# A change to a kernel

A Trainium2 kernel in raw Bass. Each change is traced through the code before it is run; then its result is given, and at the end why.

## The inputs

From the reference program:

~~~python
kernel_name = 'mk_dlrm_tower_d1_rec_r8_d8a952'
~~~

The reference program's inputs, by name, type and shape:

~~~text
r_dense_features: float32 [512, 128]
ids: int32 [512, 26]
tbl_0: float32 [1250, 128]
tbl_1: float32 [12500, 128]
tbl_2: float32 [12500, 128]
tbl_3: float32 [1000, 128]
tbl_4: float32 [1250, 128]
tbl_5: float32 [1250, 128]
tbl_6: float32 [1250, 128]
tbl_7: float32 [1250, 128]
tbl_8: float32 [125000, 128]
tbl_9: float32 [12500, 128]
tbl_10: float32 [1250, 128]
tbl_11: float32 [1250, 128]
tbl_12: float32 [12500, 128]
tbl_13: float32 [1250, 128]
tbl_14: float32 [12500, 128]
tbl_15: float32 [1000, 128]
tbl_16: float32 [1000, 128]
tbl_17: float32 [12500, 128]
tbl_18: float32 [12500, 128]
tbl_19: float32 [1000, 128]
tbl_20: float32 [12500, 128]
tbl_21: float32 [1250, 128]
tbl_22: float32 [1000, 128]
tbl_23: float32 [1250, 128]
tbl_24: float32 [1250, 128]
tbl_25: float32 [1250, 128]
W_top1: float32 [607, 512]
b_top1: float32 [512]
W_top2: float32 [512, 256]
b_top2: float32 [256]
W_top3: float32 [256, 1]
~~~

## The kernel

This version passes the check below.

~~~python
import numpy as np
import concourse.bass as bass
from concourse import mybir
from contextlib import ExitStack
TABLE_ROWS = [1250, 12500, 12500, 1000, 1250, 1250, 1250, 1250, 125000, 12500, 1250, 1250, 12500, 1250, 12500,
              1000, 1000, 12500, 12500, 1000, 12500, 1250, 1000, 1250, 1250, 1250]
TABLES = len(TABLE_ROWS)
FEATS = TABLES + 1
DIM = 128
BATCH = 512
ROWS = 128
TILES = BATCH // ROWS
H1, H2 = 512, 256
PAIRS = FEATS * (FEATS - 1) // 2
LOOKED_UP = [3, 15, 16, 19, 22, 0, 4, 5]
GATHERED = [n for n in range(TABLES) if n not in LOOKED_UP]
NL, NGA = len(LOOKED_UP), len(GATHERED)
GROUP = 4
DENSE_GROUP = 3
DENSE = NL + GROUP * DENSE_GROUP
ORDER = [n + 1 for n in LOOKED_UP + GATHERED]
ORDER.insert(DENSE, 0)
SHIFTS = FEATS // 2
CHUNKS = 3
CHUNK_F = FEATS // CHUNKS
CHUNK = CHUNK_F * SHIFTS
LP = 125
LP_MAIN = 120
def pair_rows():
    iu, ju = np.triu_indices(FEATS, k=1)
    row = {(int(a), int(b)): n for n, (a, b) in enumerate(zip(iu, ju))}
    rows = []
    for f in range(FEATS):
        for k in range(1, SHIFTS + 1):
            a, b = ORDER[f], ORDER[(f + k) % FEATS]
            rows.append(row[min(a, b), max(a, b)])
    return rows
def build(nc, dense, ids_gather, ids_lookup, tables, w_dense, w_pairs, b1, w2, b2, w3, out):
    fp32 = mybir.dt.float32
    fp32r = mybir.dt.float32r
    i32 = mybir.dt.int32
    ALU = mybir.AluOpType
    ACT = mybir.ActivationFunctionType
    Q = 32
    QUADS = ROWS // Q
    FIRST = NL
    GROUPS = [list(range(g, min(g + GROUP, FEATS - 1))) for g in range(FIRST, FEATS - 1, GROUP)] + [[FEATS - 1]]
    NG = len(GROUPS)
    BY_ACT, BY_DVE = [0, 1, 4], [2, 3, 5]
    assert sorted(BY_ACT + BY_DVE) == list(range(NG)) and DENSE_GROUP in BY_DVE
    TBUF = 4
    PBUF = 3
    KW = 2
    WARM_UP = 14
    NBUF = 3
    ACT_CHUNKS = 2
    WHERE_FIRST = {0: -1, 1: -1, 2: 0, 3: 1, 4: 2, 5: 3}
    WHERE = {0: -1, 1: 1, 2: 2, 3: 3, 4: 4, 5: 4}
    AHEAD = 2
    AFTER = [min(g + 1, NL - 2) for g in range(NG)] + [NL - 2, NL - 1]
    K1 = H1 // 128
    WRAPPED = FEATS + SHIFTS
    TRANSPOSED = [(0, CHUNK_F + SHIFTS), (CHUNK_F + SHIFTS, FEATS), (FEATS, WRAPPED)]
    COUNTS = [TABLE_ROWS[n] // LP for n in LOOKED_UP]
    CMAX = max(COUNTS)
    assert all(c * LP == TABLE_ROWS[n] for c, n in zip(COUNTS, LOOKED_UP))
    ctx = ExitStack()
    with ctx:
        def sb(name, shape, dt=fp32):
            return ctx.enter_context(nc.sbuf_tensor(name, shape, dt))
        def ps(name, shape, dt=fp32):
            return ctx.enter_context(nc.psum_tensor(name, shape, dt))
        def sem(name):
            return ctx.enter_context(nc.semaphore(name))
        zeros = sb("zeros", [128, 512], mybir.dt.bfloat16)
        identity = sb("identity", [128, 128])
        row_of = {c: sb(f"row_of{c}", [LP, c]) for c in sorted(set(COUNTS))}
        ids_now = sb("ids_now", [ROWS, 2, NGA], i32)
        w_dense_2 = sb("w_dense_2", [DIM, 2, H1])
        w_dense_sum = sb("w_dense_sum", [DIM, H1])
        w_pairs_sb = sb("w_pairs_sb", [CHUNK + 1, CHUNKS, H1])
        w2_sb = sb("w2_sb", [128, K1, H2])
        b2_sb = sb("b2_sb", [ROWS, H2])
        w3_sb = sb("w3_sb", [ROWS, H2])
        ids_wide = sb("ids_wide", [LP, NL, BATCH], i32)
        table = [sb(f"table{i}", [LP, CMAX, DIM]) for i in range(TBUF)]
        table_high = [sb(f"table_high{i}", [LP, CMAX, DIM], fp32r) for i in range(PBUF)]
        table_low = [sb(f"table_low{i}", [LP, CMAX, DIM], fp32r) for i in range(PBUF)]
        one_hot = [sb(f"one_hot{i}", [LP, CMAX, BATCH], fp32r) for i in range(NBUF)]
        distance = sb("distance", [LP, ACT_CHUNKS, BATCH])
        ones_row = sb("ones_row", [1, ROWS])
        one = sb("one", [LP, 1])
        looked_up = sb("looked_up", [DIM, NL, BATCH])
        rows = sb("rows", [ROWS, FEATS - FIRST, DIM])
        cols = sb("cols", [DIM, FEATS, ROWS])
        inter = sb("inter", [ROWS, WRAPPED * 32])
        packed = sb("packed", [ROWS, PAIRS])
        pairs = sb("pairs", [CHUNK + 1, CHUNKS, ROWS])
        h1_cols = sb("h1_cols", [128, K1, ROWS])
        h2 = sb("h2", [ROWS, H2])
        h2_w3 = sb("h2_w3", [ROWS, H2])
        y = sb("y", [ROWS, 1])
        ps_cols = [ps(f"ps_cols{i}", [DIM, GROUP, ROWS]) for i in range(2)]
        ps_gram = ps("ps_gram", [128, 2, 512])
        bank = [ps(f"bank{i}", [128, 512]) for i in range(4)]
        ps_lookup = bank[0:2]
        ps_h1 = [bank[n][:, 0:ROWS] for n in range(K1)]
        ps_pairs = [bank[K1 - 1][0:CHUNK, 0:ROWS], ps_gram[0:CHUNK, 0, 0:ROWS], ps_gram[0:CHUNK, 1, 0:ROWS]]
        ps_h2 = bank[0][:, 0:H2]
        ps_pairs_last = [ps_cols[0][0:CHUNK, 0, :]] + ps_pairs[1:]
        ps_h2_last = ps_cols[1].rearrange("p g n -> p (g n)")[:, 0:H2]
        ids_loaded = [sem(f"ids_loaded{i}") for i in range(2)]
        ids_wide_loaded = [sem(f"ids_wide_loaded{i}") for i in range(NL)]
        table_loaded = [sem(f"table_loaded{i}") for i in range(NL)]
        weights_loaded = sem("weights_loaded")
        dense_loaded = sem("dense_loaded")
        group_gathered = [sem(f"group_gathered{g}") for g in range(NG)]
        groups_begun = sem("groups_begun")
        zeros_ready = sem("zeros_ready")
        identity_zeroed = sem("identity_zeroed")
        identity_ready = sem("identity_ready")
        row_of_ready = sem("row_of_ready")
        ones_ready = sem("ones_ready")
        gram_pads_ready = sem("gram_pads_ready")
        w_dense_ready = sem("w_dense_ready")
        high_ready = sem("high_ready")
        low_ready = sem("low_ready")
        one_hot_by_dve = sem("one_hot_by_dve")
        one_hots_by_act = sem("one_hots_by_act")
        distance_ready = sem("distance_ready")
        one_ready = sem("one_ready")
        lookup_summed = sem("lookup_summed")
        lookup_copied = sem("lookup_copied")
        group_transposed = sem("group_transposed")
        cols_by_dve = sem("cols_by_dve")
        cols_by_act = sem("cols_by_act")
        looked_up_in_cols = sem("looked_up_in_cols")
        dense_multiplied = sem("dense_multiplied")
        gram_ready = sem("gram_ready")
        inter_ready = sem("inter_ready")
        packed_ready = sem("packed_ready")
        pairs_transposed = sem("pairs_transposed")
        pairs_ready = sem("pairs_ready")
        h1_summed = sem("h1_summed")
        h1_ready = sem("h1_ready")
        h2_summed = sem("h2_summed")
        h2_biased = sem("h2_biased")
        y_ready = sem("y_ready")
        y_free = sem("y_free")
        out_stored = sem("out_stored")
        inter_at = inter[:, 0:1]
        def inter_pairs(c):
            return bass.AP(inter_at.tensor, inter_at.offset + 32 + 33 * CHUNK_F * c,
                           [list(inter_at.ap[0]), [33, CHUNK_F], [32, SHIFTS]])
        block = ctx.enter_context(nc.Block())
        @block.sync
        def _(sp):
            def load_ids(t):
                sp.dma_start(ids_now[:, t % 2, :], ids_gather[t * ROWS:(t + 1) * ROWS, :])\
                  .then_inc(ids_loaded[t % 2], 16)
            def load_dense(t):
                sp.dma_start(rows[:, DENSE - FIRST, :], dense[t * ROWS:(t + 1) * ROWS, :]).then_inc(dense_loaded, 16)
            def store(t):
                sp.wait_ge(y_ready, t + 1)
                sp.dma_start(out[t * ROWS:(t + 1) * ROWS, :], y[:, :]).then_inc(out_stored, 16)
                sp.wait_ge(out_stored, 16 * (t + 1))
                sp.sem_inc(y_free, 1)
            load_ids(0)
            for i in range(NL):
                c = COUNTS[i]
                if i >= TBUF:
                    sp.wait_ge(low_ready, i - TBUF + 1)
                sp.dma_start(ids_wide[:, i, :], ids_lookup[i:i + 1, :].to_broadcast([LP, BATCH]))\
                  .then_inc(ids_wide_loaded[i], 16)
                sp.dma_start(table[i % TBUF][0:LP_MAIN, 0:c, :],
                             tables[LOOKED_UP[i]][0:c * LP_MAIN, :].rearrange("(p c) d -> p c d", c=c))\
                  .then_inc(table_loaded[i], 16)
                sp.dma_start(table[i % TBUF][LP_MAIN:LP, 0:c, :],
                             tables[LOOKED_UP[i]][c * LP_MAIN:, :].rearrange("(p c) d -> p c d", c=c))\
                  .then_inc(table_loaded[i], 16)
                if i == 0:
                    load_ids(1)
                    load_dense(0)
            sp.dma_start(w_dense_2[:, :, :], w_dense.rearrange("(a p) n -> p a n", a=2)).then_inc(weights_loaded, 16)
            sp.dma_start(w_pairs_sb[0:CHUNK, :, :],
                         w_pairs.rearrange("(c p) n -> p c n", c=CHUNKS)).then_inc(weights_loaded, 16)
            sp.dma_start(w_pairs_sb[CHUNK:CHUNK + 1, CHUNKS - 1, :],
                         b1.rearrange("(a n) -> a n", a=1)).then_inc(weights_loaded, 16)
            sp.dma_start(w2_sb[:, :, :], w2.rearrange("(c p) n -> p c n", c=K1)).then_inc(weights_loaded, 16)
            sp.dma_start(b2_sb[:, :], b2.rearrange("(a n) -> a n", a=1).to_broadcast([ROWS, H2]))\
              .then_inc(weights_loaded, 16)
            sp.dma_start(w3_sb[:, :], w3.rearrange("n a -> a n").to_broadcast([ROWS, H2]))\
              .then_inc(weights_loaded, 16)
            sp.sem_inc(y_free, 1)
            for t in range(TILES):
                if t + 2 < TILES:
                    sp.wait_ge(group_transposed, NG + NG * (t + 1))
                    load_ids(t + 2)
                if t + 1 < TILES:
                    sp.wait_ge(group_transposed, NG + NG * t + DENSE_GROUP + 1)
                    load_dense(t + 1)
                if t > 0:
                    store(t - 1)
            store(TILES - 1)
        @block.gpsimd
        def _(pool):
            nc.gpsimd.memset(identity[:, :], 0.0).then_inc(identity_zeroed, 1)
            pool.wait_ge(identity_zeroed, 1)
            nc.gpsimd.affine_select(out=identity[:, :], in_=identity[:, :], compare_op=ALU.not_equal, fill=1.0,
                                    base=0, pattern=[[-1, 128]], channel_multiplier=1).then_inc(identity_ready, 1)
            for c, t in row_of.items():
                nc.gpsimd.iota(t[:, :], pattern=[[1, c]], base=0, channel_multiplier=c,
                               allow_small_or_imprecise_dtypes=True).then_inc(row_of_ready, 1)
            with pool.Fori(0, TILES // 2) as turn:
                for half in range(2):
                    t = turn * 2 + half
                    pool.wait_ge(ids_loaded[half], 16 * (turn + 1))
                    pool.sem_inc(groups_begun, 1)
                    for g, feats in enumerate(GROUPS):
                        pool.wait_ge(group_transposed, NG * t + g + 1)
                        pool.sem_inc(groups_begun, 1)
                        for f in feats:
                            if f == DENSE:
                                continue
                            n = f - FIRST - (f > DENSE)
                            nc.gpsimd.indirect_dma_start(
                                out=rows[:, f - FIRST, :], out_offset=None, in_=tables[GATHERED[n]][:, :],
                                in_offset=bass.IndirectOffsetOnAxis(ap=ids_now[:, half, n:n + 1], axis=0),
                            ).then_inc(group_gathered[g], 16)
        @block.tensor
        def _(pe):
            def keep_warm(n):
                for _ in range(n):
                    nc.tensor.matmul(bank[K1 - 1][:, :], zeros[:, 0:128], zeros[:, :], start=True, stop=True)
            def look_up(i):
                pe.wait_ge(high_ready, i + 1)
                pe.wait_ge(low_ready, i + 1)
                if i >= 2:
                    pe.wait_ge(lookup_copied, i - 1)
                for c in range(COUNTS[i]):
                    if c < COUNTS[i] - ACT_CHUNKS:
                        pe.wait_ge(one_hot_by_dve, sum(COUNTS[:i]) - i * ACT_CHUNKS + c + 1)
                    else:
                        pe.wait_ge(one_hots_by_act, i + 1)
                    for part in (table_high, table_low):
                        last = nc.tensor.matmul(ps_lookup[i % 2][:, :], part[i % PBUF][:, c, :], one_hot[i % NBUF][:, c, :],
                                                start=c == 0 and part is table_high,
                                                stop=c == COUNTS[i] - 1 and part is table_low)
                last.then_inc(lookup_summed, 1)
            def transpose_group(g, t):
                feats = GROUPS[g]
                if g == DENSE_GROUP:
                    pe.wait_ge(dense_loaded, 16 * (t + 1))
                    pe.wait_ge(group_gathered[g], 16 * (len(feats) - 1) * (t + 1))
                else:
                    pe.wait_ge(group_gathered[g], 16 * len(feats) * (t + 1))
                if g >= 2 or not isinstance(t, int) or t > 0:
                    before, tile = (g - 2, t) if g >= 2 else (max(x for x in range(NG) if x % 2 == g), t - 1)
                    copied, groups = (cols_by_act, BY_ACT) if before in BY_ACT else (cols_by_dve, BY_DVE)
                    pe.wait_ge(copied, len(groups) * tile + groups.index(before) + 1)
                for i, f in enumerate(feats):
                    last = nc.tensor.transpose(ps_cols[g % 2][:, i, :], rows[:, f - FIRST, :], identity[:, :])
                last.then_inc(group_transposed, 1)
            def gram(t):
                pe.wait_ge(cols_by_dve, len(BY_DVE) * (t + 1))
                pe.wait_ge(cols_by_act, len(BY_ACT) * (t + 1))
                pe.wait_ge(looked_up_in_cols, t + 2)
                for q in range(Q):
                    at = q % (Q // 2) * FEATS
                    for j in range(QUADS):
                        p = Q * j + q
                        last = nc.tensor.matmul(ps_gram[32 * j:32 * j + FEATS, q // (Q // 2), at:at + FEATS],
                                                cols[:, :, p], cols[:, :, p], start=True, stop=True,
                                                tile_position=(0, 32 * j))
                last.then_inc(gram_ready, 1)
            def layers(t, fill, last_tile=False):
                def transpose_pairs(c):
                    pe.wait_ge(packed_ready, CHUNKS * t + c + 1)
                    nc.tensor.transpose((ps_pairs_last if last_tile else ps_pairs)[c], packed[:, CHUNK * c:CHUNK * (c + 1)],
                                        identity[:, :]).then_inc(pairs_transposed, 1)
                def layer1_dense(n):
                    return nc.tensor.matmul(ps_h1[n], w_dense_sum[:, 128 * n:128 * (n + 1)], cols[:, DENSE, :],
                                            start=True, stop=False)
                def layer1(c, n):
                    k = CHUNK + (c == CHUNKS - 1)
                    return nc.tensor.matmul(ps_h1[n], w_pairs_sb[0:k, c, 128 * n:128 * (n + 1)], pairs[0:k, c, :],
                                            start=False, stop=c == CHUNKS - 1)
                pe.wait_ge(h2_biased, t + 1)
                for n in range(K1 - 1):
                    layer1_dense(n)
                if last_tile:
                    layer1_dense(K1 - 1)
                    nc.tensor.matmul(ps_h2_last, ones_row[:, :], b2_sb[0:1, :], start=True, stop=False)
                fill(0)
                transpose_pairs(0)
                fill(1)
                pe.wait_ge(pairs_ready, CHUNKS * t + 1)
                if not last_tile:
                    layer1_dense(K1 - 1).then_inc(dense_multiplied, 1)
                for n in range(K1):
                    layer1(0, n)
                    if n == 0:
                        transpose_pairs(1)
                        transpose_pairs(2)
                for c in range(1, CHUNKS):
                    pe.wait_ge(pairs_ready, CHUNKS * t + c + 1)
                    for n in range(K1):
                        last = layer1(c, n)
                        if c == CHUNKS - 1:
                            last.then_inc(h1_summed, 1)
                    if c == 1:
                        fill(2)
                fill(3)
                for n in range(K1):
                    pe.wait_ge(h1_ready, K1 * t + n + 1)
                    last = nc.tensor.matmul(ps_h2_last if last_tile else ps_h2, h1_cols[:, n, :], w2_sb[:, n, :],
                                            start=n == 0 and not last_tile, stop=n == K1 - 1)
                last.then_inc(h2_summed, 1)
                fill(4)
            pe.wait_ge(zeros_ready, 2)
            keep_warm(WARM_UP)
            pe.wait_ge(identity_ready, 1)
            pe.sem_inc(group_transposed, NG)
            for n in range(NL):
                look_up(n)
                for k in range(NG + AHEAD):
                    if AFTER[k] == n:
                        transpose_group(k % NG, k // NG)
            pe.wait_ge(gram_pads_ready, 1)
            pe.wait_ge(w_dense_ready, 1)
            def transpose_at(n, t, where):
                for g in where:
                    if where[g] == n:
                        transpose_group(g, t + 1)
                        if n == 4:
                            keep_warm(2)
                if n == 0 and where is WHERE:
                    keep_warm(KW)
            gram(0)
            pe.wait_ge(lookup_copied, NL)
            layers(0, lambda n: transpose_at(n, 0, WHERE_FIRST))
            with pe.Fori(1, TILES - 1) as t:
                transpose_at(-1, t, WHERE)
                gram(t)
                layers(t, lambda n: transpose_at(n, t, WHERE))
            gram(TILES - 1)
            layers(TILES - 1, lambda n: None, last_tile=True)
        @block.scalar
        def _(act):
            def copy_group(g, t):
                act.wait_ge(group_transposed, NG * (t + 1) + g + 1)
                nc.scalar.activation(cols[:, GROUPS[g][0]:GROUPS[g][-1] + 1, :],
                                     ps_cols[g % 2][:, 0:len(GROUPS[g]), :], ACT.Copy).then_inc(cols_by_act, 1)
            def copy_lookup(i):
                act.wait_ge(lookup_summed, i + 1)
                nc.scalar.activation(looked_up[:, i, :], ps_lookup[i % 2][:, :], ACT.Copy).then_inc(lookup_copied, 1)
            def measure_distance(i):
                first = COUNTS[i] - ACT_CHUNKS
                act.wait_ge(ids_wide_loaded[i], 16)
                if i == 0:
                    act.wait_ge(row_of_ready, len(row_of))
                else:
                    act.wait_ge(one_hots_by_act, i)
                for n in range(ACT_CHUNKS):
                    nc.scalar.activation(distance[:, n, :], ids_wide[:, i, :], ACT.Square, scale=-1.0,
                                         bias=row_of[COUNTS[i]][:, first + n:first + n + 1])\
                      .then_inc(distance_ready, 1)
            def one_hots_by_distance(i):
                if i == 0:
                    act.wait_ge(one_ready, 1)
                if i >= NBUF:
                    act.wait_ge(lookup_summed, i - NBUF + 1)
                act.wait_ge(distance_ready, (i + 1) * ACT_CHUNKS)
                nc.scalar.activation(one_hot[i % NBUF][:, COUNTS[i] - ACT_CHUNKS:COUNTS[i], :], distance[:, :, :],
                                     ACT.Relu, scale=-1.0, bias=one[:, :]).then_inc(one_hots_by_act, 1)
            def place_looked_up(t):
                at = t * ROWS
                src = looked_up[:, :, bass.ds(at, ROWS)] if not isinstance(t, int) else looked_up[:, :, at:at + ROWS]
                nc.scalar.activation(cols[:, 0:NL, :], src, ACT.Copy).then_inc(looked_up_in_cols, 1)
            def layers(t, fill, last_tile=False):
                def pack(c):
                    act.wait_ge(inter_ready, len(TRANSPOSED) * t + (1 if c == 0 else len(TRANSPOSED)))
                    nc.scalar.activation(packed[:, CHUNK * c:CHUNK * (c + 1)].rearrange("p (f k) -> p f k", k=SHIFTS),
                                         inter_pairs(c), ACT.Copy).then_inc(packed_ready, 1)
                def copy_pairs(c):
                    act.wait_ge(pairs_transposed, CHUNKS * t + c + 1)
                    nc.scalar.activation(pairs[0:CHUNK, c, :], (ps_pairs_last if last_tile else ps_pairs)[c], ACT.Copy).then_inc(pairs_ready, 1)
                pack(0)
                fill(0)
                copy_pairs(0)
                pack(1)
                pack(2)
                fill(1)
                copy_pairs(1)
                copy_pairs(2)
                fill(2)
                for n in range(K1):
                    act.wait_ge(h1_summed, K1 * t + n + 1)
                    nc.scalar.activation(h1_cols[:, n, :], ps_h1[n], ACT.Relu).then_inc(h1_ready, 1)
                fill(3)
                fill(4)
            for n in range(NL + 2):
                if n < NL:
                    measure_distance(n)
                    act.wait_ge(table_loaded[n], 32)
                    if n >= PBUF:
                        act.wait_ge(lookup_summed, n - PBUF + 1)
                    nc.scalar.activation(table_high[n % PBUF][:, 0:COUNTS[n], :], table[n % TBUF][:, 0:COUNTS[n], :],
                                         ACT.Copy).then_inc(high_ready, 1)
                if n >= 2:
                    for g in BY_ACT:
                        if AFTER[g] == n - 2:
                            copy_group(g, 0)
                    if n - 2 == NL - 1:
                        act.wait_ge(lookup_copied, NL - 1)
                        nc.scalar.activation(cols[:, 0:NL - 1, :], looked_up[:, 0:NL - 1, 0:ROWS], ACT.Copy)\
                          .then_inc(looked_up_in_cols, 1)
                        act.wait_ge(lookup_summed, NL)
                        nc.scalar.activation(cols[:, NL - 1, :], ps_lookup[(NL - 1) % 2][:, 0:ROWS], ACT.Copy)\
                          .then_inc(looked_up_in_cols, 1)
                    copy_lookup(n - 2)
                if n < NL:
                    one_hots_by_distance(n)
            act.wait_ge(ones_ready, 1)
            def fill(n, t, where):
                if n == 2:
                    place_looked_up(t + 1)
                for g in BY_ACT:
                    if where.get(g) == n:
                        copy_group(g, t + 1)
            def tile(t, where):
                act.wait_ge(gram_ready, t + 1)
                fill(-1, t, where)
                layers(t, lambda n: fill(n, t, where))
            tile(0, WHERE_FIRST)
            with act.Fori(1, TILES - 1) as t:
                tile(t, WHERE)
            layers(TILES - 1, lambda n: None, last_tile=True)
        @block.vector
        def _(dve):
            def copy_group(g, t):
                dve.wait_ge(group_transposed, NG * (t + 1) + g + 1)
                nc.vector.tensor_copy(cols[:, GROUPS[g][0]:GROUPS[g][-1] + 1, :],
                                      ps_cols[g % 2][:, 0:len(GROUPS[g]), :]).then_inc(cols_by_dve, 1)
            def prepare_lookup(i):
                c = COUNTS[i]
                dve.wait_ge(ids_wide_loaded[i], 16)
                if i >= NBUF:
                    dve.wait_ge(lookup_summed, i - NBUF + 1)
                for n in range(c - ACT_CHUNKS):
                    nc.vector.tensor_scalar(one_hot[i % NBUF][:, n, :], ids_wide[:, i, :], row_of[c][:, n:n + 1], None,
                                            ALU.is_equal).then_inc(one_hot_by_dve, 1)
                    if n == c - ACT_CHUNKS - 1:
                        dve.wait_ge(high_ready, i + 1)
                        nc.vector.tensor_tensor(table_low[i % PBUF][:, 0:c, :], table[i % TBUF][:, 0:c, :],
                                                table_high[i % PBUF][:, 0:c, :].bitcast(fp32), ALU.subtract)\
                          .then_inc(low_ready, 1)
            def to_pairs(t):
                dve.wait_ge(gram_ready, t + 1)
                grams = ps_gram[:, :, 0:Q // 2 * FEATS].rearrange("p h (q m) -> p m h q", m=FEATS)
                for first, end in TRANSPOSED:
                    m, n = first % FEATS, end - first
                    nc.vector.transpose(
                        inter[:, 32 * first:32 * end].rearrange("p (m h f) -> p m h f", h=2, f=Q // 2),
                        grams[:, m:m + n, :, :]).then_inc(inter_ready, 1)
            def finish(t, last_tile=False):
                dve.wait_ge(h2_summed, t + 1)
                if not last_tile:
                    nc.vector.tensor_tensor(h2[:, :], ps_h2, b2_sb[:, :], ALU.add).then_inc(h2_biased, 1)
                    dve.wait_ge(h2_biased, t + 2)
                dve.wait_ge(y_free, t + 1)
                nc.vector.scalar_tensor_tensor(out=h2_w3[:, :], in0=ps_h2_last if last_tile else h2[:, :], scalar=0.0,
                                               in1=w3_sb[:, :], op0=ALU.max, op1=ALU.mult,
                                               accum_out=y[:, :]).then_inc(y_ready, 1)
            dve.sem_inc(h2_biased, 1)
            nc.vector.memset(zeros[:, :], 0.0).then_inc(zeros_ready, 1)
            nc.vector.memset(ones_row[:, :], 1.0).then_inc(zeros_ready, 1)
            nc.vector.memset(one[:, :], 1.0).then_inc(one_ready, 1)
            nc.vector.memset(ps_gram[:, :, :], 0.0).then_inc(gram_pads_ready, 1)
            nc.vector.memset(pairs[:, :, :], 1.0).then_inc(ones_ready, 1)
            dve.wait_ge(row_of_ready, len(row_of))
            for n in range(NL + 2):
                if n < NL:
                    prepare_lookup(n)
                for g in BY_DVE:
                    if AFTER[g] == n - 2:
                        copy_group(g, 0)
            dve.wait_ge(weights_loaded, 6 * 16)
            nc.vector.tensor_tensor(w_dense_sum[:, :], w_dense_2[:, 0, :], w_dense_2[:, 1, :], ALU.add)\
              .then_inc(w_dense_ready, 1)
            def tile(t, where):
                to_pairs(t)
                for n in range(5):
                    if n == 4:
                        finish(t)
                    for g in BY_DVE:
                        if where[g] == n:
                            if g == DENSE_GROUP:
                                dve.wait_ge(dense_multiplied, t + 1)
                            copy_group(g, t + 1)
            tile(0, WHERE_FIRST)
            with dve.Fori(1, TILES - 1) as t:
                tile(t, WHERE)
            to_pairs(TILES - 1)
            finish(TILES - 1, last_tile=True)
def kernel(**inputs):
    import concourse.bacc as bacc
    from concourse.bass_utils import run_bass_kernel_spmd
    nc = bacc.Bacc("TRN2", target_bir_lowering=False, num_devices=1)
    w1 = np.asarray(inputs["W_top1"])
    ids = np.asarray(inputs["ids"])
    laid_out = {
        "dense": inputs["r_dense_features"],
        "ids_gather": ids[:, GATHERED],
        "ids_lookup": ids[:, LOOKED_UP].T,
        **{f"tbl_{n}": inputs[f"tbl_{n}"] for n in range(TABLES)},
        "w_dense": np.concatenate([w1[:DIM], w1[DIM + PAIRS:]], axis=0),
        "w_pairs": w1[DIM:DIM + PAIRS][pair_rows()],
        "b1": inputs["b_top1"], "w2": inputs["W_top2"], "b2": inputs["b_top2"], "w3": inputs["W_top3"],
    }
    arrays, aps = {}, {}
    for name, a in laid_out.items():
        a = np.ascontiguousarray(a)
        arrays[f"in_{name}"] = a
        aps[name] = nc.dram_tensor(f"in_{name}", a.shape, mybir.dt.from_np(a.dtype), kind="ExternalInput").ap()
    out = nc.dram_tensor("out_y", (BATCH, 1), mybir.dt.float32, kind="ExternalOutput").ap()
    build(nc, aps["dense"], aps["ids_gather"], aps["ids_lookup"], [aps[f"tbl_{n}"] for n in range(TABLES)],
          aps["w_dense"], aps["w_pairs"], aps["b1"], aps["w2"], aps["b2"], aps["w3"], out)
    r = run_bass_kernel_spmd(nc, [arrays], core_ids=[0])
    return r.results[0]["out_y"]
~~~

## The check

Each version is built for the chip and then run in the instruction-level simulator with its race detector on. The run must end, and the outputs must be finite and agree with the reference within bounds. A version can fail by a data race, a semaphore race, a deadlock, NaN or inf, wrong values, a read of memory that it has not written, or a refusal by the build. The simulator fills memory that was never written with NaN and refuses most reads of bytes that still belong to an earlier tile.

## Change 1, to the kernel above

~~~diff
--- before.py
+++ after.py
@@ -332,7 +332,7 @@
                 for g in where:
                     if where[g] == n:
                         transpose_group(g, t + 1)
-                        if n == 4:
+                        if n == 4 and g == NG - 1:
                             keep_warm(2)
                 if n == 0 and where is WHERE:
                     keep_warm(KW)
~~~

### Trace

1. The diff has one hunk, in `transpose_at` on the tensor queue. The condition `if n == 4:` becomes `if n == 4 and g == NG - 1:`. It touches only how often `keep_warm(2)` runs: matmuls of `zeros` into all of `bank[K1 - 1]`, which is `bank[3]`. No semaphore, shape or buffer declaration changes.

2. The values behind the condition. `FEATS` = 27 and `FIRST` = `NL` = 8, so `range(8, 26, 4)` gives 8, 12, 16, 20, 24: five groups, and `[[FEATS - 1]]` makes six. `NG` = 6 and `NG - 1` = 5. Group 4 is [24, 25] and group 5 is [26]. `NG` is a local of `build`, read by a nested function after its assignment, so the name resolves; `g` is the loop variable, a Python int, and the test is made while building.

3. Which calls change? `WHERE_FIRST` has no entry with value 4, so tile 0 never reaches the branch. `WHERE` has `4: 4, 5: 4`, so in the `Fori(1, TILES - 1)` body, with trips t = 1 and 2, `fill(4)` issues group 4 and then group 5. Before: two warm matmuls after each group, four in all. After: none between the groups and two after group 5. The last tile passes `lambda n: None` and is untouched.

4. Does a wait count the removed matmuls? `keep_warm` has no `then_inc`. `group_transposed` is incremented by `last.then_inc(group_transposed, 1)` on the transpose itself, one per group. For t = 1, group 4 at tile 2 raises it to 6 + 12 + 5 = 23 and group 5 to 24. ACT waits in `copy_group(4, 2)` for 6·3 + 4 + 1 = 23, and DVE for 24. For t = 2 the values are 29 and 30. All are reached, so no wait loses its increment.

5. Did the removed matmuls keep group 5's transposes away from a reader? Group 4 writes `ps_cols[0]` and group 5 writes `ps_cols[1]`. Group 4 waits on its predecessor 2, in `BY_DVE` at index 1: `cols_by_dve` >= 3·2 + 2 = 8 at t = 1. Group 5 waits on predecessor 3, index 2: `cols_by_dve` >= 9. These lines guard the reuse, whatever the spacing. ACT may be copying `ps_cols[0]` while PE writes `ps_cols[1]`; each tensor is 4·128 fp32, 2 KiB, one bank, so the two lie in different banks.

6. Can the wait for 9 fail to be met? DVE's `copy_group(3, 2)` runs at n = 3, ahead of `finish`, and needs `dense_multiplied` and `group_transposed` 22, both produced by PE before `fill(4)`. DVE's later copy of group 5 follows `finish(t)` at n == 4, which needs `h2_summed`, issued just before `fill(4)`. No cycle is introduced.

7. Does the remaining warm pair, now issued sooner, collide in `bank[3]`? Its other users are `ps_h1[3]` and `ps_pairs[0]`. ACT reads `ps_h1[3]` in the Relu that raises `h1_ready` to 4t + 4. The h2 loop executes `pe.wait_ge(h1_ready, K1 * t + n + 1)` for n = 3 before `fill(4)`, so that read has ended. The `ps_pairs[0]` read ended earlier, behind `pairs_ready`. DVE's `finish` reads `bank[0]` through `ps_h2`, a different bank.

8. Did any later value depend on the bits or data the removed matmuls left? The Trainium skill's PSUM page says a first matmul of a group clears the written bits of its bank and quadrants and overwrites. The next true uses of `bank[3]` are the transpose in `transpose_pairs(0)`, then `layer1_dense(K1 - 1)` with `start=True` over all 128 partitions and columns 0 to 127. Neither needs earlier contents. Two warm matmuls still run after group 5 in any case.

9. Neighbours on the queue: after `fill(4)` comes the back edge, then `transpose_at(-1, t, WHERE)` with group 0, whose predecessor is group 4 via `cols_by_act`, or after t = 2 `gram(3)`, which waits on all copies of `cols`. The Trainium skill's TensorE page says matmuls start and finish in program order, so PE's own sequence needs no spacing. The clock gate affects speed alone.

10. Weighing: only idle-filling matmuls go, and no ordering edge goes with them. The riskiest access is the earlier whole-bank warm write to `bank[3]` after group 5, closed by `pe.wait_ge(h1_ready, K1 * t + n + 1)`. The forecast is a pass.

Verdict before the run: it passes the check (chance of passing: 97 in 100).

### Result

The version passed the check.

## Why change 1 passed

A near version failed with a data race:

~~~text
PsumBankConflict: PSUM bank conflict (core 0): Activation READ(bank3) and the earlier PE WRITE(bank3) both use PSUM bank 7, partitions 0-31, and nothing orders them: the earlier instruction is PE instruction #341 and engine Activation is only synchronized with PE instructions through #338.
Prior Instruction I-778 :  PE Matmult out=[dt.float32@bank3_set:[[512, 128], [1, 512]]] in=[dt.bfloat16@zeros_set:[[512, 128], [1, 512]], dt.bfloat16@zeros_set:[[512, 128], [1, 128]]] start_tensor_calc=True stop_tensor_calc=True tile_size=(128, 128) tile_position=(0, 0) 
[cut]
~~~

From that version to this one:

~~~diff
--- before.py
+++ after.py
@@ -333,5 +333,5 @@
                     if where[g] == n:
                         transpose_group(g, t + 1)
-                        if g == NG - 1:
+                        if n == 4 and g == NG - 1:
                             keep_warm(2)
                 if n == 0 and where is WHERE:
~~~

Passing rests on when the remaining `keep_warm(2)` writes `bank[K1 - 1]`, which also holds `ps_h1[3]`. The branch runs only for `n == 4`, so only in the `Fori` trips t = 1 and 2, where `fill(4)` follows the h2 loop. There `pe.wait_ge(h1_ready, K1 * t + n + 1)` at n = 3 proves that ACT's Relu has read `ps_h1[3]`. The four warm matmuls per trip become two, and the removed ones carried no increment.

The near version tested `g == NG - 1` alone. `WHERE_FIRST` has `5: 3`, so in tile 0 the warm pair ran at `fill(3)`: after layer 1 had summed into the bank, but before any `h1_ready` wait. ACT's `h1_summed` waits cover layer 1's matmuls, not the later warm ones. The message fits: ACT's `bank3` read is synchronized only through PE #338, while the `zeros` matmul into `bank3` is #341. That the read is the Relu of `ps_h1[3]` is likely; the reading instruction is cut. `n == 4` excludes tile 0.

The deciding rule is the message's, and the Trainium skill's PSUM page agrees: two engines on one bank and quadrant must be ordered. The warm matmul would also overwrite the sums with zeros.

On a chip. No chip run of this version is shown, and a pass in the simulator leaves that open.

The trace in hindsight. The forecast was right. Step 7 decided it, with step 3's "so tile 0 never reaches the branch".

Step 5 is false: "in `BY_DVE` at index 1: `cols_by_dve` >= 3·2 + 2 = 8" and "predecessor 3, index 2: `cols_by_dve` >= 9". `BY_DVE` is [2, 3, 5], so the indices are 0 and 1 and the waits 7 and 8. Step 6 repeats it in "the wait for 9"; the value is 8. A wait for 9 would need group 5's own copy.

Step 8 is false for t = 3, "the transpose in `transpose_pairs(0)`, then `layer1_dense(K1 - 1)`": the last tile's transpose goes to `ps_cols[0]`, and `layer1_dense(K1 - 1)` comes first.

The pass settles the doubts about cycles and lost increments in the simulator only.

To carry over. When the condition on a filler matmul into a shared PSUM bank changes, evaluate it against every schedule table, and check that each call still follows the wait proving the bank's last reader is done.
